# A change to a kernel

A Trainium2 kernel in raw Bass. Each change is traced through the code before it is run; then its result is given, and at the end why.

## The inputs

From the reference program:

~~~python
kernel_name = 'mk_xattn_ffn_d4_seqx_r4_135bb7'
~~~

The reference program's inputs, by name, type and shape:

~~~text
x: float32 [16, 112, 256]
ctx_1024: float32 [16, 375, 256]
mask_BxSxS2_bk1: bool [16, 112, 375]
mask_Bx1xS2_ik0: int32 [16, 1, 375]
L0_xattn_Wk: float32 [256, 256]
L0_xattn_bk: float32 [256]
L0_xattn_Wq: float32 [256, 256]
L0_xattn_bq: float32 [256]
L0_xattn_Wc: float32 [256, 256]
L0_xattn_bc: float32 [256]
L0_ffn_Wr: float32 [256, 8]
L0_ffn_W1: float32 [8, 256, 1024]
L0_ffn_b1: float32 [8, 1024]
L0_ffn_W2: float32 [8, 1024, 256]
L0_ffn_b2: float32 [8, 256]
L1_xattn_Wq: float32 [256, 16, 64]
L1_xattn_Wk: float32 [256, 16, 64]
L1_xattn_Wv: float32 [256, 16, 64]
L1_xattn_Wo: float32 [16, 64, 256]
L1_xattn_proj: float32 [128, 64]
L1_ffn_w1: float32 [8, 256, 128]
L1_ffn_b1: float32 [8, 128]
L1_ffn_w2: float32 [8, 128, 256]
L1_ffn_b2: float32 [8, 256]
L1_ffn_centroids: float32 [8, 256]
L1_ffn_w_route: float32 [8, 256]
L2_xattn_Wq: float32 [256, 1024]
L2_xattn_Wk: float32 [256, 1024]
L2_xattn_Wv: float32 [256, 1024]
L2_xattn_Wo: float32 [1024, 256]
L2_xattn_bo: float32 [256]
L2_ffn_rw1: float32 [256, 256]
L2_ffn_rb1: float32 [256]
L2_ffn_rw2: float32 [256, 8]
L2_ffn_rb2: float32 [8]
L2_ffn_ew1: float32 [8, 256, 512]
L2_ffn_eb1: float32 [8, 512]
L2_ffn_ew2: float32 [8, 512, 256]
L2_ffn_eb2: float32 [8, 256]
L3_xattn_Wq: float32 [256, 256]
L3_xattn_bq: float32 [256]
L3_xattn_Wk: float32 [256, 256]
L3_xattn_bk: float32 [256]
L3_xattn_Wv: float32 [256, 256]
L3_xattn_bv: float32 [256]
L3_xattn_Wo: float32 [256, 256]
L3_xattn_bo: float32 [256]
L3_ffn_Wg: float32 [256, 8]
L3_ffn_bg: float32 [8]
L3_ffn_W1: float32 [8, 256, 256]
L3_ffn_b1: float32 [8, 256]
L3_ffn_W2: float32 [8, 256, 256]
L3_ffn_b2: float32 [8, 256]
~~~

## The kernel

This version passes the check below. Parts that the changes do not touch are left out, as marked.

~~~python
from contextlib import ExitStack
import numpy as np
import concourse.bass as bass
from concourse import mybir
F32 = mybir.dt.float32
F16 = mybir.dt.float16
BF16 = mybir.dt.bfloat16
U32 = mybir.dt.uint32
ALU = mybir.AluOpType
ACT = mybir.ActivationFunctionType
AX = mybir.AxisListType
B, S, D = 16, 112, 256
SK, KT, KP = 375, 3, 125
DC = D // 128
H = 16
E = 8
GT = 4
G = B // GT
GW = GT * S
LN_EPS = 1e-5
HI, LO = 0, 1
PARTS = ((LO, HI), (HI, LO), (HI, HI))
WS = 64.0
BUSY_START, BUSY_TILE = 48, 2
BIG = 1e30
class Mem:
    def __init__(self, nc, stack, tag):
        self.nc, self.stack, self.tag = nc, stack, tag
        self.sems = []
        stack.callback(self.clear)
    def clear(self):
        if self.sems:
            self.nc.clear_and_free_semaphores(self.sems)
            self.nc.all_engine_barrier()
    def sb(self, name, shape, dt=F32):
        return self.stack.enter_context(self.nc.sbuf_tensor(f"{self.tag}_{name}", shape, dt))
    def bank(self, name):
        return self.stack.enter_context(self.nc.psum_tensor(f"{self.tag}_{name}", [128, 512], F32))
    def bank16(self, name):
        return self.stack.enter_context(self.nc.psum_tensor(f"{self.tag}_{name}", [128, 1024], F16))
    def sem(self, name):
        self.sems.append(self.nc.alloc_semaphore(f"{self.tag}_{name}"))
        return self.sems[-1]
# ... lines 44 to 46 left out
def chunked(w):
    return w.rearrange("(c p) m -> p c m", p=128)
# ... lines 49 to 54 left out
            def _(sp):
                sp.dma_start(X[:, :, :], x.rearrange("b s d -> s b d")).then_inc(x_in, 16)
                sp.wait_ge(x_in, 16)
            @block.gpsimd
            def _(pool):
                pool.memset(ident[:, :], 0.0).then_inc(blank, 1)
                pool.wait_ge(blank, 1)
                pool.affine_select(out=ident[:, :], in_=ident[:, :], compare_op=ALU.not_equal, fill=1.0,
                                   base=0, pattern=[[-1, 128]], channel_multiplier=1).then_inc(made, 1)
                pool.iota(iota8[:, :], pattern=[[1, E]], base=0, channel_multiplier=0,
                          allow_small_or_imprecise_dtypes=True).then_inc(made, 1)
def layernorm_phase(nc, tag, X, XT, ident, xn=None, fetch=None, prepare=None, prepare_act=None, kept=None):
# ... lines 67 to 70 left out
        mean_var = m.sb("mean_var", [S, B, 2]) if kept is None else kept[0]
        rstd = m.sb("rstd", [S, B]) if kept is None else kept[1]
# ... lines 73 to 75 left out
        xn = m.sb("xn", [S, B, D]) if xn is None else xn
# ... lines 77 to 83 left out
                def _(sp):
                    fetch(sp)
            if prepare is not None:
                @block.gpsimd
                def _(pool):
                    prepare(pool)
# ... lines 90 to 156 left out
            def _(pe):
                for g in range(G):
                    for c in range(DC):
                        for t in range(GT):
                            b = g * GT + t
                            if c == 0 and b < ACT_ROWS:
                                pe.wait_ge(act_rows, b + 1)
                            elif c == 0:
                                pe.wait_ge(dve_rows, b - ACT_ROWS + 1)
                            mm = pe.transpose(banks[g * DC + c][:, t * S:(t + 1) * S],
                                              xn[:, b, c * 128:(c + 1) * 128], ident[0:S, 0:S])
                        mm.then_inc(turned, 1)
def wide_attention_phase(nc, tag, X, XT, ident, ctxT, Wq, Wk, Wv, Wo, bo, mask):
    HD, NP = 64, H // 2
    C = NP
    INNER = H * HD
    TURN, WEIGH = 2, 3
    NPAIR = B * NP
# ... lines 175 to 201 left out
    with ExitStack() as st:
# ... lines 203 to 219 left out
        wk_in, w_in, rest_in = m.sem("wk_in"), m.sem("w_in"), m.sem("rest_in")
# ... lines 221 to 227 left out
        mask_made, scored, least_done, exp_done = (m.sem(n) for n in ("mask_made", "scored", "least", "exp_done"))
# ... lines 229 to 235 left out
        def fetch(sp):
            sp.dma_start(staged["k"], chunked(Wk)).then_inc(wk_in, 16)
            load_context(sp, 0)
            sp.dma_start(staged["q"], chunked(Wq)).then_inc(w_in, 16)
            sp.dma_start(staged["v"], chunked(Wv)).then_inc(w_in, 16)
            load_context(sp, 1)
            for b in range(2):
                load_mask(sp, b)
            sp.dma_start(wo, chunked(Wo)).then_inc(rest_in, 16)
            sp.dma_start(bo_bc[:, :], bo.unsqueeze(0).to_broadcast([S, D])).then_inc(rest_in, 16)
# ... lines 246 to 258 left out
        total = m.sb("total", [S, 4, 2])
# ... lines 260 to 267 left out
        with nc.Block() as block:
            @block.sync
            def _(sp):
                for s in steps:
                    for b in range(2, B):
                        t = s - NP * b
                        if t == -14:
                            sp.wait_ge(kc_split, b - 1)
                            load_context(sp, b)
                        if t == -12:
                            sp.wait_ge(mask_made, b - 1)
                            load_mask(sp, b)
# ... lines 280 to 395 left out
            def _(dve):
# ... lines 397 to 427 left out
                def low(unit):
                    kind, b, c = unit
                    n = number[unit]
                    src = p_bank[n % 2]
# ... lines 432 to 482 left out
            def _(pe):
# ... lines 484 to 520 left out
                def score(p):
                    b, c = divmod(p, NP)
                    g, t = divmod(b, GT)
                    pe.wait_ge(emptied[number["k", b, c] % 2], count(("k", b, c)))
                    if t == 0:
                        pe.wait_ge(emptied[number["q", g, c] % 2], count(("q", g, c)))
# ... lines 527 to 542 left out
                def weigh(p):
# ... lines 544 to 546 left out
                    if blk == 0:
                        last = ("v", b, (2, hf))
                        pe.wait_ge(emptied[number[last] % 2], count(last))
# ... lines 550 to 556 left out
                                               PT16[:, p % 2, x, r, j * S:(j + 1) * S],
                                               start=i == j == 0, stop=(i, j) == (2, KT - 1))
                    mm.then_inc(weighed, 1)
                for s in steps:
                    if 0 <= s < NPAIR:
# ... lines 562 to 571 stand in the diff
    NPAIR = B * NP
    VW = 2 * HD
    CONST_M, CONST_MASK = 32768.0, 65504.0
    KS = 48 + (2 if mask is not None else 0)
# ... lines 576 to 602 left out
    with ExitStack() as st:
# ... lines 604 to 628 left out
        weights_in, ident_made, bias_scaled = (m.sem(n) for n in ("weights_in", "ident_made", "bias_scaled"))
# ... lines 630 to 640 left out
        shifted, exp_done, weighed, y_out = (m.sem(n) for n in ("shifted", "exp_done", "weighed", "y_out"))
# ... lines 642 to 647 left out
        def fetch(sp):
# ... lines 649 to 994 left out
def linear_attention_phase(nc, tag, X, XT, ident, ctxT, Wq, Wk, projT, Wv, Wo):
# ... lines 996 to 1027 left out
    place, position, holder, before = {}, 0, {}, {}
    for unit in order:
        if unit[0] in ("k", "v", "q", "features", "qf"):
# ... lines 1031 to 1037 left out
    with ExitStack() as st:
# ... lines 1039 to 1050 left out
        wk_in, w_in, rest_in = m.sem("wk_in"), m.sem("w_in"), m.sem("rest_in")
# ... lines 1052 to 1058 left out
        summed, kvs_evac, den_done, inverted, divided, att_done, out_done, x_done = (
            m.sem(n) for n in ("summed", "kvs_evac", "den_done", "inverted", "divided", "att_done", "out_done", "x_done"))
# ... lines 1061 to 1063 left out
        def taken(eng, unit, r=0):
# ... lines 1065 to 1076 left out
        def fetch(sp):
            sp.dma_start(staged[:, 0, :, :], chunked(Wk)).then_inc(wk_in, 16)
            load_context(sp, 0)
            sp.dma_start(staged[:, 2, :, :], chunked(Wv)).then_inc(w_in, 16)
            sp.dma_start(staged[:, 1, :, :], chunked(Wq)).then_inc(w_in, 16)
            for r in range(2):
                sp.dma_start(pp[64 * r:64 * r + 64, :], projT).then_inc(rest_in, 16)
            load_context(sp, 1)
            sp.dma_start(wo[:, :, :], chunked(Wo)).then_inc(rest_in, 16)
# ... lines 1086 to 1105 left out
        with nc.Block() as block:
            @block.sync
            def _(sp):
                for b in range(2, B):
                    sp.wait_ge(kc_split, b - 1)
                    load_context(sp, b)
# ... lines 1112 to 1329 left out
            def _(pe):
# ... lines 1331 to 1410 left out
                def ratio(b, hf):
# ... lines 1412 to 1417 left out
                    if hf == 0 and b >= 1:
                        pe.wait_ge(x_done, b)
# ... lines 1420 to 1429 left out
                def out_product(b):
# ... lines 1431 to 1437 left out
                    mm.then_inc(out_done, 1)
                pe.wait_ge(rest_in, 48)
                for s in steps:
                    for unit in units_at(s):
                        if unit[0] == "sums":
                            sums(unit[1], unit[2])
                        elif unit[0] == "den":
                            denominators(unit[1])
                        elif unit[0] == "ratio":
                            ratio(unit[1], unit[2])
                        elif unit[0] == "out":
# ... lines 1449 to 1697 stand in the diff
            m.sem(n) for n in ("h_done", "h_made", "h_hi", "h_split", "o_done", "x_done", "gates_scaled"))
# ... lines 1699 to 1710 stand in the diff
                                       ALU.subtract).then_inc(h_split, 1)
            @block.scalar
            def _(act):
                def high_x(g):
# ... lines 1715 to 1764 stand in the diff
                    e, g = UNITS[n]
                    pe.wait_ge(w1_split, e + 1)
                    pe.wait_ge(x_split, g + 1)
                    if n >= HR:
                        pe.wait_ge(h_made, n - HR + 1)
                    for i, (z, x) in enumerate(PARTS):
                        for c in range(DC):
# ... lines 1772 to 1794 stand in the diff
        self.K = 2 if kind == "two" else 1
        self.tiles = B * S * self.K // 128 + E - 1
        self.logits = m.sb("logits", [S, B, E])
        self.best = m.sb("best", [S, B, 8])
        self.hots = [m.sb(f"hots{k}", [S, B, E]) for k in range(self.K)]
        self.weights = [m.sb(f"weights{k}", [S, B]) for k in range(self.K)]
        self.before = m.sb("before", [S, S], F16)
# ... lines 1802 to 1804 left out
        self.lane = m.sb("lane", [S, 128], F16)
# ... lines 1806 to 1810 left out
    def constants(self, pool):
# ... lines 1812 to 1817 left out
        pool.iota(self.lane[:, :], pattern=[[1, 128]], base=0, channel_multiplier=0, **loose).then_inc(self.made, 1)
# ... lines 1819 to 1830 left out
class Weights:
# ... lines 1832 to 1835 left out
        self.F, self.FC, self.W1, self.W2, self.b12 = F, F // 128, W1, W2, b12
        self.w1h = m.sb("w1h", [128, 2, DC, E, F], F16)
        self.w2h = m.sb("w2h", [128, E, self.FC, 2, D], F16)
# ... lines 1839 to 1858 left out
    def load(self, sp, n):
# ... lines 1860 to 1863 left out
        if p < self.first:
            out = self.stage[:, s, 0:self.CP * self.F].rearrange("p (c f) -> p c f", f=self.F)
            src = self.W1[e].rearrange("(c p) f -> p c f", p=128)[:, p * self.CP:(p + 1) * self.CP, :]
        else:
            q = p - self.first
            out = self.stage[:, s, 0:self.FP * D].rearrange("p (c d) -> p c d", d=D)
            src = self.W2[e].rearrange("(c p) d -> p c d", p=128)[:, q * self.FP:(q + 1) * self.FP, :]
# ... lines 1871 to 1880 left out
    def make_high(self, act, n):
        act.wait_ge(self.landed[n % self.RING], 16 * (n // self.RING + 1))
        src, dst = self.views(n, HI)
        act.mul(dst, src, WS).then_inc(self.high, 1)
    def make_low(self, dve, n):
        dve.wait_ge(self.high, n + 1)
        src, dst = self.views(n, LO)
        dve.scalar_tensor_tensor(dst, src, WS, self.views(n, HI)[1], ALU.mult, ALU.subtract).then_inc(self.split, 1)
    def fetch(self, sp):
        sp.dma_start(self.bias[:, :], self.b12).then_inc(self.bias_in, 16)
        for n in range(self.RING):
            self.load(sp, n)
# ... lines 1893 to 1917 left out
def route_phase(nc, tag, X, XT, ident, iota8, r, w, xnd, biasd, Wr, xn, x2, bias=None, rw1=None, rb1=None):
    kind = r.kind
    with ExitStack() as st:
        m = Mem(nc, st, tag)
        wr = m.sb("wr", [128, DC, E])
        lt = m.sb("lt", [128, GW])
        where = m.sb("where", [S, B, 8], U32)
        wheref = m.sb("wheref", [S, B, 8])
        weights_in, logits_done, link, hid, hid_evac, xn_stored = (
            m.sem(n) for n in ("weights_in", "logits_done", "link", "hid", "hid_evac", "xn_stored"))
        x2_hi, x2_low = m.sem("x2_hi"), [m.sem("x2_low_dve"), m.sem("x2_low_pool")]
        lt_zeroed, lt_done, lt_out = m.sem("lt_zeroed"), m.sem("lt_done"), m.sem("lt_out")
        n_in = 1
        if bias is not None:
            bias_bc = m.sb("bias_bc", [S, E])
            n_in += 1
        if kind == "two":
            w1 = m.sb("w1", [128, DC, D])
            b1 = m.sb("b1", [128, DC])
            middle = m.sb("middle", [128, DC, B * S])
            n_in += 2
        def fetch(sp):
            sp.dma_start(wr[:, :, :], chunked(Wr)).then_inc(weights_in, 16)
            if bias is not None:
                sp.dma_start(bias_bc[:, :], bias.unsqueeze(0).to_broadcast([S, E])).then_inc(weights_in, 16)
            if kind == "two":
                sp.dma_start(w1[:, :, :], chunked(rw1)).then_inc(weights_in, 16)
                sp.dma_start(b1[:, :], rb1).then_inc(weights_in, 16)
            w.fetch(sp)
        w.bias = m.sb("bias", [E, w.F + D])
# ... lines 1948 to 1950 left out
        logits_bank, lt_bank = m.bank("logits_ps"), m.bank("lt_ps")
# ... lines 1952 to 1958 left out
            def _(sp):
                for g in range(G):
                    sp.wait_ge(x2_low[g % 2], g // 2 + 1)
                    sp.dma_start(xnd.rearrange("(b s) d -> s b d", s=S)[:, g * GT:(g + 1) * GT, :],
                                 x2[:, g * GT:(g + 1) * GT, :, :].rearrange("s b z d -> s b (z d)")).then_inc(xn_stored, 16)
                w.place_bias(sp, biasd)
                sp.wait_ge(xn_stored, 16 * G)
                sp.wait_ge(w.rows_in, 16)
            @block.gpsimd
            def _(pool):
                for i, g in enumerate((1, 3)):
                    low_parts(pool, g).then_inc(x2_low[1], 1)
                r.constants(pool)
# ... lines 1972 to 2013 left out
                def step(ins):
                    count[0] += 1
                    ins.then_inc(link, 1)
                    dve.wait_ge(link, count[0])
                def wide(a):
                    return a.to_broadcast([S, B, E])
# ... lines 2020 to 2044 left out
def experts_phase(nc, tag, X, XT, ident, r, w, xnd, ytd, func, xn=None, out=None):
    K, NT, F, FC = r.K, r.tiles, w.F, w.FC
    BW = min(F, 512)
    NB = F // BW
    early = F < 1024
    HR, YR = 3, 3
# ... lines 2051 to 2053 left out
    with ExitStack() as st:
        m = Mem(nc, st, tag)
        hot = m.sb("hot", [S, B, E], F16)
# ... lines 2057 to 2069 left out
        total = m.sb("total", [S, B])
        x16 = m.sb("x16", [128, 2, 2, DC, 128], F16)
        h16 = m.sb("h16", [128, 2, 2, F], F16)
# ... lines 2073 to 2082 left out
        row, ex, picked = (v.rearrange("s (b e) -> s b e", e=E) for v in spaces[0:3])
# ... lines 2084 to 2088 left out
        h_bank = [m.bank(f"hb{i}") for i in range(HR)]
        t_bank = [(m.bank16 if early else m.bank)(f"t{i}") for i in range(2)]
        o_bank = [m.bank(f"o{i}") for i in range(2)]
        rank_bank, idx_bank = o_bank
        link, hot_done, counted, named_done, placed, indexed, idx_done, expert_known, sub_done, exp_done = (
            m.sem(n) for n in ("link", "hot_done", "counted", "named_done", "placed", "indexed", "idx_done", "expert_known",
                               "sub_done", "exp_done"))
# ... lines 2096 to 2098 left out
        turned, x_ready, h_done, h_made, t_done, h_hi, h_low, o_done, y_half, y_done, x_done, added = (
            m.sem(n) for n in ("turned", "x_ready", "h_done", "h_made", "t_done", "h_hi", "h_low", "o_done", "y_half",
                               "y_done", "x_done", "added"))
# ... lines 2102 to 2104 left out
        with nc.Block() as block:
# ... lines 2106 to 2307 left out
            def _(dve):
                count = [0]
                def step(ins):
                    count[0] += 1
                    ins.then_inc(link, 1)
                    dve.wait_ge(link, count[0])
                def wide(a):
                    return a.to_broadcast([S, B, E])
# ... lines 2316 to 2402 left out
                else:
                    step(dve.tensor_scalar(other[:, :], destf[:, :], float(ROWS + 1), -float(ROWS + 1), ALU.is_ge, ALU.mult))
                    step(dve.tensor_tensor(other[:, :], destf[:, :], other[:, :], ALU.add))
                    dve.tensor_scalar(src_row[:, :], other[:, :], float(ROWS - 1), None, ALU.min).then_inc(idx_done, 1)
# ... lines 2407 to 2409 left out
                dve.tensor_tensor(dest[:, :], destf[:, :], other[:, :], ALU.add).then_inc(idx_done, 1)
# ... lines 2411 to 2435 left out
                if xn is not None:
                    dve.wait_ge(added, B)
                for g in range(G):
                    dve.wait_ge(got_in[g], 16 * K)
                    if r.kind == "one":
                        rows = slice(g * GT, (g + 1) * GT)
                        dve.scalar_tensor_tensor(out=X[:, rows, :], in0=got[:, 0, rows, :], scalar=1.0 / WS,
                                                 in1=X[:, rows, :], op0=ALU.mult, op1=ALU.add).then_inc(x_done, GT)
                        continue
                    for k in range(K):
                        for b in range(g * GT, (g + 1) * GT):
                            if k > 0:
                                dve.wait_ge(x_done, K * GT * g + (k - 1) * GT + b - g * GT + 1)
                            dve.scalar_tensor_tensor(
                                out=X[:, b, :], in0=got[:, k, b, :], scalar=r.weights[k][:, b:b + 1],
                                in1=X[:, b, :], op0=ALU.mult, op1=ALU.add).then_inc(x_done, 1)
                dve.wait_ge(x_done, K * B)
def build(nc, a, out, stop=8):
    with ExitStack() as st:
        m = Mem(nc, st, "all")
        X = m.sb("X", [S, B, D])
        XT = m.sb("XT", [128, DC, B * S])
        gates = m.sb("gates", [S, E, B])
        ident = m.sb("ident", [128, 128])
        iota8 = m.sb("iota8", [128, E])
# ... lines 2461 to 2464 left out
        def sparse_ffn(t, kind, W1, W2, b12, F, func, Wr, bias=None, add_xn=False, rw1=None, rb1=None, out=None):
            with ExitStack() as st2:
                r = Route(Mem(nc, st2, f"r{t}"), kind)
                w = Weights(nc, Mem(nc, st2, f"w{t}"), W1, W2, b12, F)
                with ExitStack() as st3:
                    xn = w.rows_space() if F == 1024 else Mem(nc, st2 if add_xn else st3, f"x{t}").sb("xn", [S, B, D])
                    x2 = w.parts_space() if F == 1024 else Mem(nc, st3, f"y{t}").sb("x2", [S, B, 2, D], F16)
                    route_phase(nc, f"q{t}", X, XT, ident, iota8, r, w, xnd, biasd, Wr, xn, x2, bias=bias, rw1=rw1, rb1=rb1)
                experts_phase(nc, f"f{t}", X, XT, ident, r, w, xnd, ytd, func, xn=xn if add_xn else None, out=out)
        def sub0():
            narrow_attention_phase(nc, "a0", X, XT, ident, a["ctxT"], a["L0_WqT"], a["L0_WkT"], a["L0_WcT"],
                                   a["L0_xattn_bc"], a["L0_bq"], a["L0_bk"], ctx=a["ctx_1024"])
        def sub1():
            sparse_ffn(1, "prob", a["L0_ffn_W1"], a["L0_ffn_W2"], a["L0_b12"], 1024, ACT.Gelu,
                       a["L0_ffn_Wr"])
        def sub2():
# ... lines 2481 to 2491 stand in the diff
        def sub5():
            sparse_ffn(5, "two", a["L2_ffn_ew1"], a["L2_ffn_ew2"], a["L2_b12"], 512, ACT.Silu,
                       a["L2_ffn_rw2"], bias=a["L2_ffn_rb2"], add_xn=True, rw1=a["L2_ffn_rw1"], rb1=a["L2_rb1"])
        def sub6():
            narrow_attention_phase(nc, "a6", X, XT, ident, a["ctxT"], a["L3_Wq"], a["L3_Wk"], a["L3_xattn_Wo"],
# ... lines 2497 to 2502 left out
        for sub in (sub0, sub1, sub2, sub3, sub4, sub5, sub6, sub7)[first_sub:stop]:
# ... lines 2504 to 2524 left out
    for layer, one, two in (("L0", "L0_ffn_b1", "L0_ffn_b2"), ("L2", "L2_ffn_eb1", "L2_ffn_eb2"), ("L3", "L3_ffn_b1", "L3_ffn_b2")):
# ... lines 2526 to 2541 left out
~~~

## The check

Each version is built for the chip and then run in the instruction-level simulator with its race detector on. The run must end, and the outputs must be finite and agree with the reference within bounds. A version can fail by a data race, a semaphore race, a deadlock, NaN or inf, wrong values, a read of memory that it has not written, or a refusal by the build. The simulator fills memory that was never written with NaN and refuses most reads of bytes that still belong to an earlier tile.

## Change 1, to the kernel above

~~~diff
--- before.py
+++ after.py
@@ -562,10 +562,10 @@
                         score(s)
                     if 0 <= s - TURN < NPAIR:
                         turn(s - TURN)
+                    if 0 <= s - WEIGH < NPAIR:
+                        weigh(s - WEIGH)
                     for unit in units_at(s):
                         project(unit)
-                    if 0 <= s - WEIGH < NPAIR:
-                        weigh(s - WEIGH)
 def narrow_attention_phase(nc, tag, X, XT, ident, ctxT, Wq, Wk, Wo, bo, bq, bk, ctx=None, Wv=None, bv=None, mask=None):
     HD, NP = 16, H // 2
     LAG = 13
@@ -1449,249 +1449,60 @@
                             out_product(unit[1])
                         else:
                             project(unit)
-def router_phase(nc, tag, X, XT, gates, ident, iota8, kind, b2, Wr=None, bias=None, cent=None,
-                 rw1=None, rb1=None, hots=None, weights=None, xn=None, add_xn=False, prefetch=None):
-    LW = 2 * E if kind == "cos" else E
+def dense_ffn_phase(nc, tag, X, XT, gates, ident, W1, W2, b1, b2, Wr, cent):
+    F = 128
+    HR, HB, AHEAD = 4, 3, 4
+    LW = 2 * E
+    UNITS = [(e, g) for e in range(E) for g in range(G)]
+    NU = len(UNITS)
+    SETS = [s for n in range(NU) for s in ([("bias", n)] if n < G else []) + [("unit", n)]]
+    at = {s: k for k, s in enumerate(SETS)}
+    group = [n if kind == "bias" else UNITS[n][1] for kind, n in SETS]
+    previous = [max([i for i in range(k) if group[i] == group[k]], default=None) for k in range(len(SETS))]
     with ExitStack() as st:
         m = Mem(nc, st, tag)
+        w1 = m.sb("w1", [128, E, DC, F])
+        w2 = m.sb("w2", [128, E, D])
+        b1s = m.sb("b1s", [128, E, 1])
         wr = m.sb("wr", [128, DC, LW])
-        if weights is None:
-            b2s = m.sb("b2s", [E, D])
+        b2s = m.sb("b2s", [E, D])
+        cn = m.sb("cn", [E, D])
+        mean_var, rstd = m.sb("mean_var", [S, B, 2]), m.sb("rstd", [S, B])
+        small_in, w_in = m.sem("small_in"), m.sem("w_in")
+        def fetch(sp):
+            sp.dma_start(cn[:, :], cent).then_inc(small_in, 16)
+            sp.dma_start(wr[:, :, E:LW], chunked(Wr)).then_inc(small_in, 16)
+            sp.dma_start(b2s[:, :], b2).then_inc(small_in, 16)
+            sp.dma_start(w1[:, :, :, :], W1.rearrange("e (c p) f -> p e c f", p=128)).then_inc(w_in, 16)
+            sp.dma_start(w2[:, :, :], W2.rearrange("e p f -> p e f")).then_inc(w_in, 16)
+            sp.dma_start(b1s[:, :, :], b1).then_inc(w_in, 16)
+        layernorm_phase(nc, tag + "n", X, XT, ident, fetch=fetch, kept=(mean_var, rstd))
+        cjunk = m.sb("cjunk", [E, D])
+        cstat = m.sb("cstat", [E, 3])
+        xstat = m.sb("xstat", [S, 3, B])
+        both = m.sb("both", [S, B, LW])
         logits = m.sb("logits", [S, B, E])
         lt = m.sb("lt", [128, GW])
         best = m.sb("best", [S, B, 8])
-        where = m.sb("where", [S, B, 8], U32)
-        wheref = m.sb("wheref", [S, B, 8])
         hot = m.sb("hot", [S, B, E])
-        hot1 = m.sb("hot1", [S, B, E]) if hots is None else hots[0]
-        hot2 = m.sb("hot2", [S, B, E]) if hots is None or kind != "two" else hots[1]
         ex = m.sb("ex", [S, B, E])
         total = m.sb("total", [S, B])
-        gT = m.sb("gT", [E, B, S])
-        weights_in, added, logits_done, link, exp_done, sub_done, gates_done = (
-            m.sem(n) for n in ("weights_in", "added", "logits", "link", "exp", "sub", "gates"))
-        gt_turned, gt_evac, out_done, x_done = (m.sem(n) for n in ("gt", "gt_evac", "out", "x_done"))
-        c_sq, c_norm, c_scaled, c_turned, c_in, x_sq, x_norm = (
-            m.sem(n) for n in ("c_sq", "c_norm", "c_scaled", "c_turned", "c_in", "x_sq", "x_norm"))
-        hid, hid_evac = m.sem("hid"), m.sem("hid_evac")
-        n_in = 2 if weights is None else 1
-        if bias is not None:
-            bias_bc = m.sb("bias_bc", [S, E])
-            n_in += 1
-        if kind == "cos":
-            cn = m.sb("cn", [E, D])
-            cjunk = m.sb("cjunk", [E, D])
-            cstat = m.sb("cstat", [E, 3])
-            mean_var, rstd = m.sb("mean_var", [S, B, 2]), m.sb("rstd", [S, B])
-            xstat = m.sb("xstat", [S, 3, B])
-            both = m.sb("both", [S, B, LW])
-            n_in += 1
-        if kind == "two":
-            w1 = m.sb("w1", [128, DC, D])
-            b1 = m.sb("b1", [128, DC])
-            hidden = m.sb("hidden", [128, DC, B * S])
-            n_in += 2
-        def fetch(sp):
-            if weights is None:
-                sp.dma_start(b2s[:, :], b2).then_inc(weights_in, 16)
-            sp.dma_start(wr[:, :, LW - E:LW], chunked(Wr)).then_inc(weights_in, 16)
-            if bias is not None:
-                sp.dma_start(bias_bc[:, :], bias.unsqueeze(0).to_broadcast([S, E])).then_inc(weights_in, 16)
-            if kind == "cos":
-                sp.dma_start(cn[:, :], cent).then_inc(weights_in, 16)
-            if kind == "two":
-                sp.dma_start(w1[:, :, :], chunked(rw1)).then_inc(weights_in, 16)
-                sp.dma_start(b1[:, :], rb1).then_inc(weights_in, 16)
-            if prefetch is not None:
-                prefetch(sp)
-        layernorm_phase(nc, tag + "n", X, XT, ident, xn=xn, fetch=fetch,
-                        kept=(mean_var, rstd) if kind == "cos" else None)
-        bank = m.bank("logits_ps")
-        gt_bank = [m.bank(f"gt{i}") for i in range(4)]
-        ob = [m.bank(f"ob{i}") for i in range(2)]
-        extra = m.bank("extra")
-        lt_bank = gt_bank[0] if kind == "cos" else extra
-        lt_zeroed, lt_done, lt_out = m.sem("lt_zeroed"), m.sem("lt_done"), m.sem("lt_out")
-        with nc.Block() as block:
-            if add_xn:
-                @block.gpsimd
-                def _(pool):
-                    for t in range(B):
-                        pool.tensor_tensor(X[:, t, :], X[:, t, :], xn[:, t, :], ALU.add).then_inc(added, 1)
-                    pool.wait_ge(added, B)
-            @block.tensor
-            def _(pe):
-                pe.wait_ge(weights_in, 16 * n_in)
-                if kind == "cos":
-                    pe.wait_ge(c_scaled, 1)
-                    for c in range(DC):
-                        mm = pe.transpose(extra[:, c * E:(c + 1) * E], cn[:, c * 128:(c + 1) * 128], ident[0:E, 0:E])
-                    mm.then_inc(c_turned, 1)
-                    pe.wait_ge(c_in, 1)
-                src = XT
-                if kind == "two":
-                    src = hidden
-                    n = 0
-                    for g in range(G):
-                        for f in range(DC):
-                            if n >= 4:
-                                pe.wait_ge(hid_evac, n - 3)
-                            for c in range(DC):
-                                mm = pe.matmul(gt_bank[n % 4][:, 0:GW], w1[:, c, f * 128:(f + 1) * 128],
-                                               XT[:, c, g * GW:(g + 1) * GW], start=c == 0, stop=c == DC - 1)
-                            mm.then_inc(hid, 1)
-                            n += 1
-                    pe.wait_ge(hid_evac, n)
-                pe.wait_ge(lt_zeroed, 1)
-                for c in range(DC):
-                    for g in range(G):
-                        mm = pe.matmul(lt_bank[32 * g:32 * g + LW, 0:GW], wr[:, c, :], src[:, c, g * GW:(g + 1) * GW],
-                                       start=c == 0, stop=c == DC - 1)
-                mm.then_inc(lt_done, 1)
-                pe.wait_ge(lt_out, 1)
-                for t in range(GT):
-                    mm = pe.transpose(bank[0:S, t * 128:(t + 1) * 128], lt[:, t * S:(t + 1) * S], ident[:, :])
-                mm.then_inc(logits_done, 1)
-                if weights is not None:
-                    return
-                pe.wait_ge(gates_done, 1)
-                for g in range(G):
-                    for t in range(GT):
-                        mm = pe.transpose(gt_bank[g][0:E, t * S:(t + 1) * S], gates[:, :, g * GT + t], ident[0:S, 0:S])
-                    mm.then_inc(gt_turned, 1)
-                for t in range(B):
-                    if t % GT == 0:
-                        pe.wait_ge(gt_evac, t // GT + 1)
-                    if t >= 2:
-                        pe.wait_ge(x_done, t - 1)
-                    pe.matmul(ob[t % 2][0:S, 0:D], gT[:, t, :], b2s[:, :], start=True, stop=True).then_inc(out_done, 1)
-            @block.scalar
-            def _(act):
-                if kind == "cos":
-                    act.wait_ge(c_sq, 1)
-                    act.activation(cstat[:, 1:2], cstat[:, 0:1], ACT.Sqrt).then_inc(c_norm, 1)
-                    act.wait_ge(c_turned, 1)
-                    act.copy(wr[:, :, 0:E], extra[:, 0:DC * E].rearrange("p (c e) -> p c e", e=E)).then_inc(c_in, 1)
-                    act.wait_ge(x_sq, 1)
-                    act.activation(xstat[:, 1, :], xstat[:, 0, :], ACT.Sqrt, scale=float(D)).then_inc(x_norm, 1)
-                    act.wait_ge(lt_done, 1)
-                    act.copy(lt[:, :], lt_bank[:, 0:GW]).then_inc(lt_out, 1)
-                if kind == "two":
-                    act.wait_ge(weights_in, 16 * n_in)
-                    for n in range(G * DC):
-                        g, f = divmod(n, DC)
-                        act.wait_ge(hid, n + 1)
-                        act.activation(hidden[:, f, g * GW:(g + 1) * GW], gt_bank[n % 4][:, 0:GW], ACT.Silu,
-                                       bias=b1[:, f:f + 1]).then_inc(hid_evac, 1)
-                if kind != "one":
-                    act.wait_ge(sub_done, 1)
-                    act.activation(ex[:, :, :], ex[:, :, :], ACT.Exp).then_inc(exp_done, 1)
-                for g in range(G if weights is None else 0):
-                    act.wait_ge(gt_turned, g + 1)
-                    act.copy(gT[:, g * GT:(g + 1) * GT, :],
-                             gt_bank[g][0:E, 0:GW].rearrange("p (t s) -> p t s", t=GT)).then_inc(gt_evac, 1)
-            @block.vector
-            def _(dve):
-                count = [0]
-                def step(ins):
-                    count[0] += 1
-                    ins.then_inc(link, 1)
-                    dve.wait_ge(link, count[0])
-                def wide(a):
-                    return a.to_broadcast([S, B, E])
-                dve.memset(lt_bank[:, :], 0.0).then_inc(lt_zeroed, 1)
-                dve.wait_ge(weights_in, 16 * n_in)
-                if kind == "cos":
-                    dve.tensor_tensor_reduce(cjunk[:, :], cn[:, :], cn[:, :], 1.0, 0.0, ALU.mult, ALU.add,
-                                             cstat[:, 0:1]).then_inc(c_sq, 1)
-                    dve.wait_ge(c_norm, 1)
-                    step(dve.tensor_scalar(cstat[:, 1:2], cstat[:, 1:2], 1e-12, None, ALU.max))
-                    step(dve.reciprocal(cstat[:, 2:3], cstat[:, 1:2]))
-                    dve.tensor_scalar(cn[:, :], cn[:, :], cstat[:, 2:3], None, ALU.mult).then_inc(c_scaled, 1)
-                    step(dve.tensor_tensor(xstat[:, 0, :], mean_var[:, :, 1], rstd[:, :], ALU.mult))
-                    dve.tensor_tensor(xstat[:, 0, :], xstat[:, 0, :], rstd[:, :], ALU.mult).then_inc(x_sq, 1)
-                    dve.wait_ge(x_norm, 1)
-                    step(dve.tensor_scalar(xstat[:, 1, :], xstat[:, 1, :], 1e-12, None, ALU.max))
-                    step(dve.reciprocal(xstat[:, 2, :], xstat[:, 1, :]))
-                if kind != "cos":
-                    dve.wait_ge(lt_done, 1)
-                    dve.tensor_copy(lt[:, :], lt_bank[:, 0:GW]).then_inc(lt_out, 1)
-                dve.wait_ge(logits_done, 1)
-                tokens = bank[0:S, :].rearrange("s (t g l) -> s g t l", t=GT, l=32)
-                grouped = lambda x: x.rearrange("s (g t) l -> s g t l", t=GT)
-                if kind == "cos":
-                    step(dve.tensor_copy(grouped(both[:, :, :]), tokens[:, :, :, 0:LW]))
-                    step(dve.tensor_tensor(logits[:, :, :], both[:, :, 0:E], wide(xstat[:, 2, :].unsqueeze(2)), ALU.mult))
-                    step(dve.tensor_tensor(logits[:, :, :], logits[:, :, :], both[:, :, E:LW], ALU.add))
-                elif bias is not None:
-                    step(dve.tensor_tensor(grouped(logits[:, :, :]), tokens[:, :, :, 0:E],
-                                           bias_bc[:, :].unsqueeze(1).unsqueeze(1).to_broadcast([S, G, GT, E]), ALU.add))
-                else:
-                    step(dve.tensor_copy(grouped(logits[:, :, :]), tokens[:, :, :, 0:E]))
-                for t in range(B):
-                    ins = dve.max(best[:, t, :], logits[:, t, :])
-                step(ins)
-                if kind == "cos":
-                    step(dve.tensor_tensor(hot[:, :, :], logits[:, :, :], wide(best[:, :, 1:2]), ALU.is_ge))
-                else:
-                    for t in range(B):
-                        ins = dve.max_index(where[:, t, :], best[:, t, :], logits[:, t, :])
-                    step(ins)
-                    step(dve.tensor_copy(wheref[:, :, :], where[:, :, :]))
-                    lane = iota8[0:S, :].unsqueeze(1).to_broadcast([S, B, E])
-                    step(dve.tensor_tensor(hot1[:, :, :], lane, wide(wheref[:, :, 0:1]), ALU.is_equal))
-                    if kind == "two":
-                        step(dve.tensor_tensor(hot2[:, :, :], lane, wide(wheref[:, :, 1:2]), ALU.is_equal))
-                        step(dve.tensor_tensor(hot[:, :, :], hot1[:, :, :], hot2[:, :, :], ALU.add))
-                    else:
-                        step(dve.tensor_copy(hot[:, :, :], hot1[:, :, :]))
-                out = gates[:, :, :].rearrange("s e b -> s b e")
-                if kind == "one":
-                    dve.tensor_copy(out, hot[:, :, :]).then_inc(gates_done, 1)
-                else:
-                    dve.tensor_tensor(ex[:, :, :], logits[:, :, :], wide(best[:, :, 0:1]), ALU.subtract).then_inc(sub_done, 1)
-                    dve.wait_ge(exp_done, 1)
-                    if kind != "prob":
-                        step(dve.tensor_tensor(ex[:, :, :], ex[:, :, :], hot[:, :, :], ALU.mult))
-                    step(dve.tensor_reduce(total[:, :], ex[:, :, :], AX.X, ALU.add))
-                    step(dve.reciprocal(total[:, :], total[:, :]))
-                    dve.tensor_tensor(out, (hot if kind == "prob" else ex)[:, :, :], wide(total[:, :].unsqueeze(2)),
-                                      ALU.mult).then_inc(gates_done, 1)
-                if weights is not None:
-                    dve.wait_ge(gates_done, 1)
-                    for n, w in enumerate(weights):
-                        step(dve.tensor_tensor(ex[:, :, :], out, (hot1, hot2)[n][:, :, :], ALU.mult))
-                        step(dve.tensor_reduce(w[:, :], ex[:, :, :], AX.X, ALU.add))
-                    return
-                for t in range(B):
-                    dve.wait_ge(out_done, t + 1)
-                    dve.tensor_tensor(X[:, t, :], ob[t % 2][0:S, 0:D], X[:, t, :], ALU.add).then_inc(x_done, 1)
-                dve.wait_ge(x_done, B)
-def ffn_weights(nc, m, W1, W2, b1, F):
-    FC = F // 128
-    w1 = m.sb("w1", [128, E, DC, F])
-    w2 = m.sb("w2", [128, E, FC, D])
-    b1s = m.sb("b1s", [128, E, FC])
-    w_in = m.sem("w_in")
-    def fetch(sp):
-        sp.dma_start(w1[:, :, :, :], W1.rearrange("e (c p) f -> p e c f", p=128)).then_inc(w_in, 16)
-        sp.dma_start(w2[:, :, :, :], W2.rearrange("e (c p) f -> p e c f", p=128)).then_inc(w_in, 16)
-        sp.dma_start(b1s[:, :, :], b1).then_inc(w_in, 16)
-    return w1, w2, b1s, w_in, fetch
-def ffn_phase(nc, tag, X, XT, gates, w1, w2, b1s, w_in, func):
-    HR, HB = 4, 3
-    UNITS = [(e, g) for e in range(E) for g in range(G)]
-    NU = len(UNITS)
-    with ExitStack() as st:
-        m = Mem(nc, st, tag)
+        scaled = m.sb("scaled", [S, E, B])
+        gT16 = m.sb("gT16", [E, 2, B, S], F16)
+        b2h = m.sb("b2h", [E, 2, D], F16)
         x16 = m.sb("x16", [128, G, 2, DC, GW], F16)
-        w1h = m.sb("w1h", [128, E, 2, DC, 128], F16)
+        w1h = m.sb("w1h", [128, E, 2, DC, F], F16)
         w2h = m.sb("w2h", [128, E, 2, D], F16)
         h = m.sb("h", [128, HB, GW])
         h16 = m.sb("h16", [128, HB, 2, GW], F16)
-        scaled = m.sb("scaled", [S, E, B])
         h_bank = [m.bank(f"hb{i}") for i in range(HR)]
         o_bank = [m.bank(f"o{i}") for i in range(GT)]
+        cent_bank, lt_bank, logits_bank, gt_bank = o_bank[0], o_bank[1], o_bank[2], o_bank
+        c_sq, c_norm, c_scaled, c_turned, c_in, x_sq, x_norm = (
+            m.sem(n) for n in ("c_sq", "c_norm", "c_scaled", "c_turned", "c_in", "x_sq", "x_norm"))
+        lt_zeroed, lt_done, lt_out, logits_done, link, sub_done, exp_done, gates_done = (
+            m.sem(n) for n in ("lt_zeroed", "lt_done", "lt_out", "logits_done", "link", "sub_done", "exp_done", "gates_done"))
+        gt_turned, gt_hi, gt_split, b2_hi, b2_split = (m.sem(n) for n in ("gt_turned", "gt_hi", "gt_split", "b2_hi", "b2_split"))
         x_hi, x_split, w1_hi, w1_split, w2_hi, w2_split = (
             m.sem(n) for n in ("x_hi", "x_split", "w1_hi", "w1_split", "w2_hi", "w2_split"))
         h_done, h_made, h_hi, h_split, o_done, x_done, gates_scaled = (
@@ -1699,12 +1510,10 @@
         with nc.Block() as block:
             @block.gpsimd
             def _(pool):
-                def split_x(g):
+                for g in range(G):
                     pool.wait_ge(x_hi, g + 1)
                     pool.tensor_tensor(x16[:, g, LO, :, :], XT[:, :, g * GW:(g + 1) * GW], x16[:, g, HI, :, :],
                                        ALU.subtract).then_inc(x_split, 1)
-                for g in range(G):
-                    split_x(g)
                 for n in range(NU):
                     pool.wait_ge(h_hi, n + 1)
                     pool.tensor_tensor(h16[:, n % HB, LO, :], h[:, n % HB, :], h16[:, n % HB, HI, :],
@@ -1715,50 +1524,115 @@
                     act.copy(x16[:, g, HI, :, :], XT[:, :, g * GW:(g + 1) * GW]).then_inc(x_hi, 1)
                 def high_weights(e):
                     act.mul(w1h[:, e, HI, :, :], w1[:, e, :, :], WS).then_inc(w1_hi, 1)
-                    act.mul(w2h[:, e, HI, :], w2[:, e, 0, :], WS).then_inc(w2_hi, 1)
+                    act.mul(w2h[:, e, HI, :], w2[:, e, :], WS).then_inc(w2_hi, 1)
+                def high_gates(g):
+                    act.wait_ge(gt_turned, g + 1)
+                    act.copy(gT16[:, HI, g * GT:(g + 1) * GT, :],
+                             gt_bank[g][0:E, 0:GW].rearrange("p (t s) -> p t s", t=GT)).then_inc(gt_hi, 1)
+                act.wait_ge(c_sq, 1)
+                act.activation(cstat[:, 1:2], cstat[:, 0:1], ACT.Sqrt).then_inc(c_norm, 1)
+                act.wait_ge(x_sq, 1)
+                act.activation(xstat[:, 1, :], xstat[:, 0, :], ACT.Sqrt, scale=float(D)).then_inc(x_norm, 1)
+                act.wait_ge(c_turned, 1)
+                act.copy(wr[:, :, 0:E], cent_bank[:, 0:DC * E].rearrange("p (c e) -> p c e", e=E)).then_inc(c_in, 1)
                 high_x(0)
                 act.wait_ge(w_in, 48)
                 high_weights(0)
                 high_x(1)
+                act.mul(b2h[:, HI, :], b2s[:, :], WS).then_inc(b2_hi, 1)
+                act.wait_ge(lt_done, 1)
+                act.copy(lt[:, :], lt_bank[:, 0:GW]).then_inc(lt_out, 1)
                 high_x(2)
                 high_weights(1)
                 high_x(3)
+                act.wait_ge(sub_done, 1)
+                act.activation(ex[:, :, :], ex[:, :, :], ACT.Exp).then_inc(exp_done, 1)
                 for n, (e, g) in enumerate(UNITS):
                     act.wait_ge(h_done, n + 1)
                     if n >= HB:
                         act.wait_ge(h_split, n - HB + 1)
-                    act.activation(h[:, n % HB, :], h_bank[n % HR][:, 0:GW], func, bias=b1s[:, e, 0:1],
+                    act.activation(h[:, n % HB, :], h_bank[n % HR][:, 0:GW], ACT.Gelu, bias=b1s[:, e, 0:1],
                                    scale=1.0 / WS).then_inc(h_made, 1)
                     act.wait_ge(h_made, n + 1)
                     if n >= HB:
-                        act.wait_ge(o_done, GT * (n - HB + 1))
+                        act.wait_ge(o_done, GT * (at["unit", n - HB] + 1))
                     act.copy(h16[:, n % HB, HI, :], h[:, n % HB, :]).then_inc(h_hi, 1)
+                    if n == 0:
+                        for i in range(G):
+                            high_gates(i)
                     if g == 2 and e + 2 < E:
                         high_weights(e + 2)
             @block.vector
             def _(dve):
+                count = [0]
+                def step(ins):
+                    count[0] += 1
+                    ins.then_inc(link, 1)
+                    dve.wait_ge(link, count[0])
+                def wide(a):
+                    return a.to_broadcast([S, B, E])
                 def low_weights(e):
                     dve.wait_ge(w1_hi, e + 1)
                     dve.scalar_tensor_tensor(w1h[:, e, LO, :, :], w1[:, e, :, :], WS, w1h[:, e, HI, :, :], ALU.mult,
                                              ALU.subtract).then_inc(w1_split, 1)
                     dve.wait_ge(w2_hi, e + 1)
-                    dve.scalar_tensor_tensor(w2h[:, e, LO, :], w2[:, e, 0, :], WS, w2h[:, e, HI, :], ALU.mult,
+                    dve.scalar_tensor_tensor(w2h[:, e, LO, :], w2[:, e, :], WS, w2h[:, e, HI, :], ALU.mult,
                                              ALU.subtract).then_inc(w2_split, 1)
+                dve.wait_ge(small_in, 48)
+                dve.tensor_tensor_reduce(cjunk[:, :], cn[:, :], cn[:, :], 1.0, 0.0, ALU.mult, ALU.add,
+                                         cstat[:, 0:1]).then_inc(c_sq, 1)
+                step(dve.tensor_tensor(xstat[:, 0, :], mean_var[:, :, 1], rstd[:, :], ALU.mult))
+                dve.tensor_tensor(xstat[:, 0, :], xstat[:, 0, :], rstd[:, :], ALU.mult).then_inc(x_sq, 1)
+                dve.wait_ge(c_norm, 1)
+                step(dve.tensor_scalar(cstat[:, 1:2], cstat[:, 1:2], 1e-12, None, ALU.max))
+                step(dve.reciprocal(cstat[:, 2:3], cstat[:, 1:2]))
+                dve.tensor_scalar(cn[:, :], cn[:, :], cstat[:, 2:3], None, ALU.mult).then_inc(c_scaled, 1)
+                dve.memset(lt_bank[:, :], 0.0).then_inc(lt_zeroed, 1)
+                dve.wait_ge(x_norm, 1)
+                step(dve.tensor_scalar(xstat[:, 1, :], xstat[:, 1, :], 1e-12, None, ALU.max))
+                step(dve.reciprocal(xstat[:, 2, :], xstat[:, 1, :]))
+                low_weights(0)
+                dve.wait_ge(b2_hi, 1)
+                dve.scalar_tensor_tensor(b2h[:, LO, :], b2s[:, :], WS, b2h[:, HI, :], ALU.mult,
+                                         ALU.subtract).then_inc(b2_split, 1)
+                dve.wait_ge(logits_done, 1)
+                tokens = logits_bank[0:S, :].rearrange("s (t g l) -> s g t l", t=GT, l=32)
+                step(dve.tensor_copy(both[:, :, :].rearrange("s (g t) l -> s g t l", t=GT), tokens[:, :, :, 0:LW]))
+                step(dve.tensor_tensor(logits[:, :, :], both[:, :, 0:E], wide(xstat[:, 2, :].unsqueeze(2)), ALU.mult))
+                step(dve.tensor_tensor(logits[:, :, :], logits[:, :, :], both[:, :, E:LW], ALU.add))
+                for t in range(B):
+                    ins = dve.max(best[:, t, :], logits[:, t, :])
+                step(ins)
+                dve.tensor_tensor(ex[:, :, :], logits[:, :, :], wide(best[:, :, 0:1]), ALU.subtract).then_inc(sub_done, 1)
+                step(dve.tensor_tensor(hot[:, :, :], logits[:, :, :], wide(best[:, :, 1:2]), ALU.is_ge))
+                dve.wait_ge(exp_done, 1)
+                step(dve.tensor_tensor(ex[:, :, :], ex[:, :, :], hot[:, :, :], ALU.mult))
+                step(dve.tensor_reduce(total[:, :], ex[:, :, :], AX.X, ALU.add))
+                step(dve.reciprocal(total[:, :], total[:, :]))
+                dve.tensor_tensor(gates[:, :, :].rearrange("s e b -> s b e"), ex[:, :, :], wide(total[:, :].unsqueeze(2)),
+                                  ALU.mult).then_inc(gates_done, 1)
+                low_weights(1)
+                dve.wait_ge(gates_done, 1)
                 dve.tensor_scalar(scaled[:, :, :], gates[:, :, :], 1.0 / WS, None, ALU.mult).then_inc(gates_scaled, 1)
-                low_weights(0)
-                low_weights(1)
+                for g in range(G):
+                    dve.wait_ge(gt_hi, g + 1)
+                    dve.tensor_tensor(gT16[:, LO, g * GT:(g + 1) * GT, :],
+                                      gt_bank[g][0:E, 0:GW].rearrange("p (t s) -> p t s", t=GT),
+                                      gT16[:, HI, g * GT:(g + 1) * GT, :], ALU.subtract).then_inc(gt_split, 1)
                 dve.wait_ge(gates_scaled, 1)
-                for n, (e, g) in enumerate(UNITS):
+                for k, (kind, n) in enumerate(SETS):
+                    g = group[k]
                     for t in range(GT):
                         b = g * GT + t
-                        dve.wait_ge(o_done, GT * n + t + 1)
-                        if e >= 1:
-                            dve.wait_ge(x_done, GT * (n - G) + t + 1)
-                        dve.scalar_tensor_tensor(out=X[:, b, :], in0=o_bank[t][0:S, 0:D], scalar=scaled[:, e, b:b + 1],
+                        dve.wait_ge(o_done, GT * k + t + 1)
+                        if previous[k] is not None:
+                            dve.wait_ge(x_done, GT * previous[k] + t + 1)
+                        by = 1.0 / WS if kind == "bias" else scaled[:, UNITS[n][0], b:b + 1]
+                        dve.scalar_tensor_tensor(out=X[:, b, :], in0=o_bank[t][0:S, 0:D], scalar=by,
                                                  in1=X[:, b, :], op0=ALU.mult, op1=ALU.add).then_inc(x_done, 1)
-                    if g == 1 and 1 <= e < E - 1:
-                        low_weights(e + 1)
-                dve.wait_ge(x_done, E * B)
+                    if kind == "unit" and g == 1 and 1 <= UNITS[n][0] < E - 1:
+                        low_weights(UNITS[n][0] + 1)
+                dve.wait_ge(x_done, GT * len(SETS))
             @block.tensor
             def _(pe):
                 def hidden(n):
@@ -1772,23 +1646,52 @@
                             mm = pe.matmul(h_bank[n % HR][:, 0:GW], w1h[:, e, z, c, :], x16[:, g, x, c, :],
                                            start=i == c == 0, stop=(i, c) == (2, DC - 1))
                     mm.then_inc(h_done, 1)
-                def output(n):
-                    e, g = UNITS[n]
-                    pe.wait_ge(w2_split, e + 1)
-                    pe.wait_ge(h_split, n + 1)
+                def output(k):
+                    kind, n = SETS[k]
+                    if kind == "bias":
+                        pe.wait_ge(gt_split, G)
+                        pe.wait_ge(b2_split, 1)
+                    else:
+                        pe.wait_ge(w2_split, UNITS[n][0] + 1)
+                        pe.wait_ge(h_split, n + 1)
                     for t in range(GT):
-                        if n >= 1:
-                            pe.wait_ge(x_done, GT * (n - 1) + t + 1)
+                        if k >= 1:
+                            pe.wait_ge(x_done, GT * (k - 1) + t + 1)
                         for i, (x, z) in enumerate(PARTS):
-                            mm = pe.matmul(o_bank[t][0:S, 0:D], h16[:, n % HB, x, t * S:(t + 1) * S], w2h[:, e, z, :],
-                                           start=i == 0, stop=i == 2)
+                            if kind == "bias":
+                                mm = pe.matmul(o_bank[t][0:S, 0:D], gT16[:, x, n * GT + t, :], b2h[:, z, :],
+                                               start=i == 0, stop=i == 2)
+                            else:
+                                mm = pe.matmul(o_bank[t][0:S, 0:D], h16[:, n % HB, x, t * S:(t + 1) * S],
+                                               w2h[:, UNITS[n][0], z, :], start=i == 0, stop=i == 2)
                         mm.then_inc(o_done, 1)
-                for n in range(NU):
+                pe.wait_ge(c_scaled, 1)
+                for c in range(DC):
+                    mm = pe.transpose(cent_bank[:, c * E:(c + 1) * E], cn[:, c * 128:(c + 1) * 128], ident[0:E, 0:E])
+                mm.then_inc(c_turned, 1)
+                pe.wait_ge(c_in, 1)
+                pe.wait_ge(lt_zeroed, 1)
+                for c in range(DC):
+                    for g in range(G):
+                        mm = pe.matmul(lt_bank[32 * g:32 * g + LW, 0:GW], wr[:, c, :], XT[:, c, g * GW:(g + 1) * GW],
+                                       start=c == 0, stop=c == DC - 1)
+                mm.then_inc(lt_done, 1)
+                hidden(0)
+                pe.wait_ge(lt_out, 1)
+                for t in range(GT):
+                    mm = pe.transpose(logits_bank[0:S, t * 128:(t + 1) * 128], lt[:, t * S:(t + 1) * S], ident[:, :])
+                mm.then_inc(logits_done, 1)
+                for n in range(1, AHEAD):
                     hidden(n)
-                    if n >= 2:
-                        output(n - 2)
-                output(NU - 2)
-                output(NU - 1)
+                pe.wait_ge(gates_done, 1)
+                for g in range(G):
+                    for t in range(GT):
+                        mm = pe.transpose(gt_bank[g][0:E, t * S:(t + 1) * S], gates[:, :, g * GT + t], ident[0:S, 0:S])
+                    mm.then_inc(gt_turned, 1)
+                for k, (kind, n) in enumerate(SETS):
+                    output(k)
+                    if kind == "unit" and n + AHEAD < NU:
+                        hidden(n + AHEAD)
 class Route:
     def __init__(self, m, kind):
         self.kind = kind
@@ -2481,11 +2384,8 @@
             linear_attention_phase(nc, "a2", X, XT, ident, a["ctxT"], a["L1_Wq"], a["L1_Wk"], a["L1_projT"],
                                    a["L1_Wv"], a["L1_Wo"])
         def sub3():
-            with ExitStack() as st2:
-                w1, w2, b1s, w_in, prefetch = ffn_weights(nc, Mem(nc, st2, "w3"), a["L1_ffn_w1"], a["L1_ffn_w2"], a["L1_b1"], 128)
-                router_phase(nc, "r3", X, XT, gates, ident, iota8, "cos", a["L1_ffn_b2"], Wr=a["L1_wrT"],
-                             cent=a["L1_ffn_centroids"], prefetch=prefetch)
-                ffn_phase(nc, "f3", X, XT, gates, w1, w2, b1s, w_in, ACT.Gelu)
+            dense_ffn_phase(nc, "f3", X, XT, gates, ident, a["L1_ffn_w1"], a["L1_ffn_w2"], a["L1_b1"], a["L1_ffn_b2"],
+                            a["L1_wrT"], a["L1_ffn_centroids"])
         def sub4():
             wide_attention_phase(nc, "a4", X, XT, ident, a["ctxT"], a["L2_xattn_Wq"], a["L2_xattn_Wk"], a["L2_xattn_Wv"],
                                  a["L2_xattn_Wo"], a["L2_xattn_bo"], a["mask_BxSxS2_bk1"])
~~~

### Trace

1. Inventory of the diff.
 - Hunk 1 (`wide_attention_phase`, PE): `weigh(s - WEIGH)` moves ahead of `project(unit)`.
 - Hunk 2: `router_phase`, `ffn_weights` and `ffn_phase` go. `dense_ffn_phase` arrives with buffers w1, w2, wr, cn, gT16 and b2h, four `h_bank`, four `o_bank` (also serving as cent, lt, logits and gt banks), and SETS.
 - Hunk 3 (pool): `split_x` is inlined.
 - Hunk 4 (ACT, DVE): routing is merged with the expert loop; `o_done` and `x_done` are indexed by set.
 - Hunk 5 (PE): `output(k)` gains a bias branch; the routing products come first; hidden runs AHEAD = 4 units in front.
 - Hunk 6: `sub3` calls the new function.

2. Hunk 1. `weigh` waits `emptied[number[last] % 2]` for `("v", b, (2, hf))`. Could that unit now be projected in the same step, after the wait? The lines defining `steps` and `units_at` are left out, so this stays undecided. The phase is used by sub4, which comes after sub3.

3. Space and banks. Banks: 4 + 4 = 8 × 2 KiB, exactly PSUM. SBUF per partition: resident X 16384, XT 14336 and about 1 KiB more; new buffers before the layernorm about 18.8 KB and after it about 56 KB. The sum is near 107 KB, far below the roughly 208 KiB usable.

4. SETS by hand. NU = 32. For n < 4 the entries alternate bias n, unit n; so `at["unit", 0]` = 1, unit 3 is 7, unit 4 is 8, unit 5 is 9, unit 31 is 35. There are 36 sets, and `x_done` ends at 144, matching `GT * len(SETS)`. `previous` for unit 0 is set 0; for unit 4 (group 0) it is set 1.

5. Loads. `small_in` gathers three DMAs, and DVE waits 48, the full sum. ACT reads b2s after `c_sq`, which follows that wait. PE reads wr after `c_scaled` and `c_in`. w1, w2 and b1s are behind `act.wait_ge(w_in, 48)`. Every first read has its writer ahead of it.

6. Shared banks: can a routing use meet another in one bank?
 - `o_bank[0]`: the centroid transposes are read by ACT, and PE waits `c_in`.
 - `o_bank[1]`: the DVE memset precedes `lt_zeroed`; ACT's copy gives `lt_out`, awaited by PE.
 - `o_bank[2]`: DVE's token copy ends in `step`, before `gates_done`, awaited before the gate transposes.
 - Gate banks: ACT copies bank g after `gt_turned` g + 1, DVE reads it after `gt_hi` g + 1, and the first output waits `gt_split` 4. Readers of a bank never overlap, which the Trainium skill's PSUM page requires even of two reads.

7. Operands. The gate subtraction has one PSUM and one SBUF input, the output being fp16 in SBUF. The bias product is gT16 [8, 112] against b2h [8, 256], fp32 into o_bank. b2h carries WS and `by` is 1/WS, so the scale cancels. Pool touches only SBUF. These are legal.

8. Startup progress. DVE raises `c_sq` and `x_sq`, ACT answers `c_norm` and `x_norm`, DVE raises `c_scaled`, PE transposes, ACT sets `c_in`, then runs high_x(0) and high_weights(0). DVE's low_weights(0) sets `w1_split` = 1 and hidden(0) runs. ACT copies lt, the logits follow, then `sub_done`, `exp_done`, `gates_done`. hidden(1) to hidden(3) have e = 0 and need only `w1_split` 1 and `x_split` up to 4. DVE runs low_weights(1): ACT made high_weights(1) before waiting on `sub_done`, so `w1_split` reaches 2. ACT's unit 0 then `high_gates`, so `gt_split` reaches 4 and output(0) may run.

9. First trips. PE: output(0) bias 0, output(1) unit 0, hidden(4), output(2), output(3) unit 1, hidden(5), and so on. hidden(4) has e = 1 and needs `w1_split` 2, present. ACT at n = 3 waits `o_done` 4 × (1 + 1) = 8, given by outputs 0 and 1, and output(1) needs `h_split` 1. ACT at n = 4 waits 4 × (3 + 1) = 16, given by output(3). These close.

10. Does the greater lead of hidden fit the late weight splits? In the old PE loop, hidden(8) came after output(5): `hidden(n)` then `output(n - 2)`, with output(5) at n = 7. In the new one, `hidden(n + AHEAD)` follows output of unit n, so hidden(8) comes right after output(8), which is unit 4.
 - hidden(8): `UNITS[8]` = (2, 0), and `pe.wait_ge(w1_split, e + 1)` asks for 3.
 - `w1_split` is raised only by `low_weights`. Calls 0 and 1 precede the DVE loop. The next is under `kind == "unit" and g == 1 and 1 <= UNITS[n][0] < E - 1`. Unit 1, (0, 1), fails on e = 0. The first to pass is unit 5, (1, 1), which is set 9, calling low_weights(2).
 - That call sits after set 9's inner loop, whose first line waits `o_done` ≥ 4 × 9 + 0 + 1 = 37.
 - PE has issued outputs 0 to 8, so `o_done` stops at 36. output(9) follows hidden(8) in PE program order.

11. Could anything else break that circle? ACT's high_weights(2) is issued at n = 2 and satisfies `w1_hi` 3, but it raises `w1_hi`, not `w1_split`. Pool never raises it. PE's queue cannot help: the skill allows only weight loads to be pulled ahead, with matmuls in program order, and output(9) lies behind a wait. So PE waits for DVE's third split and DVE waits for PE's 37th output. The circle depends on no timing.

12. Weighing. Steps 5 to 7 show no earlier race or refusal in sub3, and the order in sub4 is unseen and later. The certain fault is the wait cycle at hidden(8) in sub3: `w1_split` stuck at 2 and `o_done` at 36. The forecast is a deadlock.

Verdict before the run: it deadlocks (chance of passing: 3 in 100).

### Result

The version deadlocked.

~~~text
DeadlockException: Deadlock detected!
simulate(): machine quiescent with 17 timeline(s) still parked — deadlock:
  core 0 I-23505: parked on SemWait { wait: SyncWait { sync_type: semaphore, id: 130, ant_name: Some("f3_h_hi"), wait_mode: sem_ge_imm, wait_value: Some(9), wait_reg: None }, receive_overhead_ns: 35 }
  core 0 I-23629: parked on SemWait { wait: SyncWait { sync_type: semaphore, id: 128, ant_name: Some("f3_h_done"), wait_mode: sem_ge_imm, wait_value: Some(9), wait_reg: None }, receive_overhead_ns: 4 }
  core 0 I-23948: parked on SemWait { wait: SyncWait { sync_type: semaphore, id: 132, ant_name: Some("f3_o_done"), wait_mode: sem_ge_imm, wait_value: Some(37), wait_reg: None }, receive_overhead_ns: 11 }
[cut]
~~~

## Trying a fix

Step 10 found this circle: DVE's `f3_o_done` wait for 37 is set 9's first, while PE holds at hidden(8) for `w1_split` 3. The waits for 9 on `f3_h_done` (ACT) and `f3_h_hi` (Pool) are unit 8 starving behind it.

~~~diff
--- before.py
+++ after.py
@@ -1631,5 +1631,5 @@
                         dve.scalar_tensor_tensor(out=X[:, b, :], in0=o_bank[t][0:S, 0:D], scalar=by,
                                                  in1=X[:, b, :], op0=ALU.mult, op1=ALU.add).then_inc(x_done, 1)
-                    if kind == "unit" and g == 1 and 1 <= UNITS[n][0] < E - 1:
+                    if kind == "unit" and g == 0 and 1 <= UNITS[n][0] < E - 1:
                         low_weights(UNITS[n][0] + 1)
                 dve.wait_ge(x_done, GT * len(SETS))
~~~

low_weights(2) now follows set 8, whose last `o_done` wait is for 36, already supplied before hidden(8). For each later expert the split likewise follows unit 4e, just when hidden(4e + 4) needs it; ACT made the high parts at unit 4e - 2. Six calls still cover experts 2 to 7, and no buffer or count grows. The remaining risk is hunk 1: sub4 was never reached, and its `steps` and `units_at` are unseen. Chance of passing: 85 in 100.

The patched version passed the check.

The patched version passes, which confirms that hidden(8) no longer depends on set 9; it was not run on a chip. The patch cures the fault and keeps the four-unit lead. It leaves no slack: PE holds hidden(8) until DVE has finished set 8 and raised `w1_split` to 3. `AHEAD = 3` would also break the circle, at one unit of lead (not run). Hunk 1 was never run alone.

## Why change 1 failed

The code's own wait order decides: a wait must not need, directly or through another engine's waits, an increment that stands behind it in its own engine's program order. The old PE loop kept to this, since it issued output(5), whose completion releases the split for expert 2, before hidden(8). The Trainium skill's page on TensorE says that matmuls start and complete in program order, so a chip would hang too (not run).

The trace in hindsight. Steps 10 and 11 decided it, and the recount of sets in step 4 on which they rest holds. Step 2 rested on left-out lines; its doubt about `weigh` before `project` is settled for the simulator, because the patched version keeps that order and passes. The same pass leaves the shared `o_bank` uses of step 6 clean there.

To carry over. When a software pipeline's lead is lengthened or its issue order turned round, recount for the first unit of each new weight set whether the step that prepares those weights hangs on an output issued after that unit.
